# A change to a kernel

A Trainium2 kernel in raw Bass. Each change is traced through the code before it is run; then its result is given, and at the end why.

## The inputs

From the reference program:

~~~python
kernel_name = 'mk_gnn_preln_d2_gnn_r8_a3a6a4'
~~~

The reference program's inputs, by name, type and shape:

~~~text
x: float32 [2500, 1024]
src: int32 [40000]
dst: int32 [40000]
edge_weight: float32 [40000]
L0_gnn_W: float32 [1024, 1024]
L1_gnn_rms_w: float32 [1024]
L1_gnn_W_down: float32 [1024, 256]
L1_gnn_Wl: float32 [256, 256]
L1_gnn_Wr: float32 [256, 256]
L1_gnn_att: float32 [4, 64]
L1_gnn_W_up: float32 [256, 1024]
~~~

## The kernel

This version passes the check below. Parts that the changes do not touch are left out, as marked.

~~~python
from contextlib import ExitStack
import numpy as np
# ... lines 3 to 8 stand in the diff
AX = mybir.AxisListType
P = 128
NODES = 2500
EDGES = 40000
FEAT = 1024
HID = 256
HEADS = 4
HDIM = HID // HEADS
LN_EPS = 1e-5
RMS_EPS = 1e-6
SLOPE = 0.2
ROWS = 125
TILES = NODES // ROWS
PAIRS = TILES // 2
CHUNKS = 17
BLOCK = CHUNKS * P
EDGES_PAD = EDGES + BLOCK
MAX_BLOCKS = TILES * (EDGES // BLOCK + 2)
KF = FEAT // P
KH = HID // P
HALF = FEAT // 2
# ... lines 30 to 37 stand in the diff
GROUP = 4
GROUPS = TILES // GROUP
WROUND = 5
C_ID, C_IOTA, C_EDGE = 0, 128, 256
C_BASE = C_EDGE + EROW
C_NODE = C_BASE + TILES
# ... lines 44 to 60 left out
def gnn(nc, x, src, dst, edge_weight, w0, rms_w, w_down, wl, wr, att, w_up, const, out):
    ctx = ExitStack()
    with ctx:
        def sb(name, shape, dt=F32):
            return ctx.enter_context(nc.sbuf_tensor(name, shape, dt))
        def sem(name):
            return ctx.enter_context(nc.semaphore(name))
        def sems(name, n):
            return [sem(f"{name}{i}") for i in range(n)]
        h1_dram = nc.dram_tensor("h1_rows", (NODES, FEAT), F32, kind="Internal").ap()
        xl_dram = nc.dram_tensor("xl_rows", (NODES + 2 * ROWS, HID), F32, kind="Internal").ap()
        xr_dram = nc.dram_tensor("xr_rows", (NODES + 2 * ROWS, HID), F32, kind="Internal").ap()
        bank = ctx.enter_context(nc.psum_tensor("bank", [P, 8, 512], F32))
# ... lines 74 to 112 stand in the diff
        win = sb("win", [1, 4 * TILES], I32)
        rmsw_sb = sb("rmsw_sb", [P, KF])
        stats = sb("stats", [ROWS, GROUP, 2, 6])
        mv = sb("mv", [ROWS, GROUP, 2])
        sd = sb("sd", [ROWS, GROUP])
        sd2 = sb("sd2", [ROWS, GROUP])
# ... lines 119 to 129 stand in the diff
        m_run = sb("m_run", [ROWS, HEADS])
        m_new = sb("m_new", [ROWS, HEADS])
        m_neg = sb("m_neg", [ROWS, HEADS])
        m_part = sb("m_part", [ROWS, HEADS, NSEG])
        m_blk = sb("m_blk", [ROWS, HEADS])
        fade_in = sb("fade_in", [ROWS, HEADS])
        fade = sb("fade", [ROWS, HEADS])
        score = sb("score", [P, CHUNKS * HEADS])
# ... lines 138 to 144 stand in the diff
        s_dst_all = sem("dst_all_loaded")
        s_small = sem("small_weights_loaded")
        s_w0 = sem("w0_loaded")
        s_wready = sem("weights_prepared")
        s_x = sems("x_loaded", GROUPS)
        s_ends = sem("window_ends_found")
# ... lines 151 to 153 left out
        s_win = sem("windows_ready")
        s_var = sem("variance_ready")
        s_sd = sem("deviation_ready")
        s_nrm = sem("norm_ready")
        s_h = sem("h1_ready")
        s_hst = sems("h1_stored", GROUPS)
        s_edges = sems("edges_loaded", 2)
        s_srcfree = sems("src_used", 2)
# ... lines 162 to 167 stand in the diff
        d_tp = sem("agg_turned")
        d_tlo = sem("agg_turned_lo_copied")
        d_thi = sem("agg_turned_hi_copied")
        d_y = sem("layer0_ready")
        d_var = sem("variance2_ready")
        d_sd = sem("deviation2_ready")
# ... lines 174 to 179 stand in the diff
        d_htp = sem("h2_turned")
        d_hlo = sem("h2_turned_lo_copied")
        d_hhi = sem("h2_turned_hi_copied")
        d_xd = sem("down_ready")
        d_xds = sem("down_copied")
        d_xdt = sem("down_turned")
        d_xdts = sem("down_turned_copied")
        d_xlr = sem("xlr_ready")
        d_xlrs = sem("xlr_copied")
        s_xst = sems("xlr_stored", 2)
# ... lines 190 to 192 left out
        c_row = sem("dst_row_loaded")
# ... lines 194 to 220 left out
        s_tick = sem("wait_stands_alone")
        def wait_alone(eng, semaphore, value):
            eng.wait_ge(semaphore, value)
            eng.sem_inc(s_tick, 1)
        def by_rows(eng, pairs, done):
            for a, b in ((0, 112), (112, ROWS)):
# ... lines 227 to 232 stand in the diff
            return at
        def xlr_all_stored(eng):
            for p in range(2):
                eng.wait_ge(s_xst[p], 32 * (PAIRS + 1))
        @block.sync
        def _(sp):
            x_by_tile = x.rearrange("(t p) f -> p t f", p=ROWS)
            h1_by_tile = h1_dram.rearrange("(t p) f -> p t f", p=ROWS)
            def group(i):
# ... lines 242 to 252 stand in the diff
            sp.dma_start(att_row[:], att.rearrange("h d -> (h d)").partition_broadcast(ROWS)).then_inc(s_small, 16)
            sp.wait_ge(s_wready, 1)
            for h in range(HEADS):
                a = (h * HDIM) % P
                sp.dma_start(att_m[a:a + HDIM, h * HDIM // P, h:h + 1],
                             att[h:h + 1, :].rearrange("o d -> d o"),
                             allow_slow_non_contiguous=True).then_inc(s_small, 16)
# ... lines 260 to 269 stand in the diff
                    g0, g1, other = tile_blocks(sp, t)
                    first = sp.value_load(win[0:1, bass.ds(FIRST + t, 1)], min_val=0, max_val=EDGES)
                    with sp.Fori(g0, g1) as g:
                        e0 = nc.s_assert_within(first + (g - g0) * BLOCK, 0, EDGES)
                        sp.wait_ge(s_srcfree[par], g + 1)
                        wait_alone(sp, s_dstfree[par], g + 1)
                        for what, to in ((src, src_sb), (dst, dst_sb), (edge_weight, ew_sb)):
                            sp.dma_start(to[:, par, :], what[bass.ds(e0, BLOCK)].rearrange("(p c) -> p c", p=P)
                                         ).then_inc(s_edges[par], 16)
            xlr_all_stored(sp)
            with sp.Fori(0, PAIRS) as pair:
                for par in range(2):
                    t = pair * 2 + par
                    sp.wait_ge(c_xlrfree[par], pair + 1)
                    for i, what in enumerate((xl_dram, xr_dram)):
                        sp.dma_start(xlr_in[:, par, i, :], what[bass.ds(t * ROWS, ROWS)]).then_inc(c_xlr[par], 16)
                    g0, g1, other = tile_blocks(sp, t)
                    first = sp.value_load(win[0:1, bass.ds(FIRST + t, 1)], min_val=0, max_val=EDGES)
                    with sp.Fori(g0, g1) as g:
                        blk = g + other
                        e0 = nc.s_assert_within(first + (g - g0) * BLOCK, 0, EDGES)
                        sp.wait_ge(c_srcfree[par], g + 1)
                        wait_alone(sp, c_dstfree[par], g + 1)
                        for what, to in ((src, src_sb), (dst, dst_sb)):
# ... lines 294 to 300 stand in the diff
            pool.wait_ge(s_win, 1)
            for i in range(GROUPS):
                pool.wait_ge(s_hst[i], 32)
            with pool.Fori(0, PAIRS) as pair:
                for par in range(2):
                    g0, g1, other = tile_blocks(pool, pair * 2 + par)
                    with pool.Fori(g0, g1) as g:
# ... lines 308 to 317 stand in the diff
                for par in range(2):
                    g0, g1, other = tile_blocks(pool, pair * 2 + par)
                    with pool.Fori(g0, g1) as g:
                        pool.wait_ge(c_edges[par], 32 * (g + 1))
                        wait_alone(pool, c_xgfree[par], g + 1)
                        for s, (c0, n) in enumerate(SEGS):
                            for c in range(c0, c0 + n):
                                nc.gpsimd.indirect_dma_start(
                                    out=xg[par][:, c, :], out_offset=None, in_=xl_dram[0:NODES],
                                    in_offset=bass.IndirectOffsetOnAxis(ap=src_sb[:, par, c:c + 1], axis=0)).then_inc(c_gat[par][s], 16)
        @block.scalar
        def _(act):
            def sqrt_of(to, of, waits, value, done):
                act.wait_ge(waits, value)
                nc.scalar.activation(to, of, ACT.Sqrt).then_inc(done, 1)
            for i in range(GROUPS):
                sqrt_of(sd2[:], sd[:], s_var, i + 1, s_sd)
                act.wait_ge(s_nrm, i + 1)
                if i >= 2:
                    act.wait_ge(s_hst[i - 2], 32)
# ... lines 338 to 377 stand in the diff
                    t = pair * 2 + par
                    g0, g1, other = tile_blocks(act, t)
                    with act.Fori(g0, g1) as g:
                        blk = g + other
                        for s, (c0, n) in enumerate(SEGS):
                            ago = 4 * NSEG + 4 * (s - 1) if s >= 2 else 4 * NSEG if s == 0 else 4 * (NSEG - 1)
                            act.wait_ge(c_eb, blk * (4 * NSEG) + ago)
                            for h in range(KH):
                                act.wait_ge(c_msg, blk * (2 * NSEG) + 2 * s + h + 1)
                                nc.scalar.activation(act_t[s % 2][:, h, 0:n * P], bank[:, h + 6 * (s % 2), 0:n * P],
                                                     ACT.Relu, scale=1.0 - SLOPE).then_inc(c_rl, 1)
                        act.wait_ge(c_fin, blk + 1)
                        nc.scalar.activation(fade[:], fade_in[:], ACT.Exp).then_inc(c_fade, 1)
                        act.wait_ge(c_ec, blk + 1)
# ... lines 392 to 394 left out
                    nc.scalar.activation(attn_t[:], bank[:, 4, 0:KH * ROWS].rearrange("p (k n) -> p k n", k=KH),
                                         ACT.Copy).then_inc(c_ats, 1)
# ... lines 397 to 399 left out
        @block.vector
        def _(dve):
            V = nc.vector
            def norm(k, waits, value):
                dve.wait_ge(waits, value)
                V.reciprocal(rstd[:, 0:k], sd2[:, 0:k])
# ... lines 406 to 412 stand in the diff
                for s in (s_dstfree[p], c_dstfree[p], c_xlrfree[p], c_xgfree[p]):
                    dve.sem_inc(s, 1)
            dve.sem_inc(c_rowfree, 1)
            dve.sem_inc(c_ebfree, 2)
            for i in range(GROUPS):
                dve.wait_ge(s_x[i], 32)
# ... lines 419 to 422 left out
                if i:
                    dve.wait_ge(s_h, GROUP * i)
                for j in range(GROUP):
                    V.bn_aggr(mv[:, j, :], stats[:, j, :, :].rearrange("p a b -> p (a b)"))
                dve.drain()
                V.tensor_scalar(sd[:], mv[:, :, 1], LN_EPS, None, ALU.add).then_inc(s_var, 1)
                norm(GROUP, s_sd, i + 1).then_inc(s_nrm, 1)
# ... lines 430 to 451 stand in the diff
            dve.drain()
            V.tensor_scalar(wcol[:, 0:1], endc[:, 0:1], -1.0, NONE, ALU.mult, ALU.add)
            dve.drain()
            V.tensor_tensor(wcol[:, 1:2], endc[:, 1:2], wcol[:, 0:1], ALU.subtract)
            dve.drain()
            V.tensor_scalar(wcol[:, 1:2], wcol[:, 1:2], -1.0 - (BLOCK - 1) / 2, 1.0 / BLOCK, ALU.add, ALU.mult)
# ... lines 458 to 464 left out
            V.tensor_copy(win[:], bank[0:1, 3, 0:4 * TILES]).then_inc(s_win, 1)
            dve.wait_ge(s_small, 16 * (6 + HEADS))
            for k in range(KF):
                V.tensor_scalar(wd_sb[:, k, :], wd_sb[:, k, :], rmsw_sb[:, k:k + 1], None, ALU.mult)
            for h in range(HEADS):
# ... lines 470 to 511 stand in the diff
                for par in range(2):
                    t = pair * 2 + par
                    dve.wait_ge(c_xlr[par], 32 * (pair + 1))
                    V.tensor_tensor(self_a, xlr_in[:, par, 0, :], xlr_in[:, par, 1, :], ALU.add)
                    V.tensor_copy(acc[:, :, 0:HDIM], xlr_in[:, par, 0, :].rearrange("p (h d) -> p h d", h=HEADS))
# ... lines 517 to 523 left out
                    g0, g1, other = tile_blocks(dve, t)
                    with dve.Fori(g0, g1) as g:
                        blk = g + other
                        dve.drain()
                        dve.wait_ge(c_edges[par], 32 * (g + 1))
                        V.tensor_scalar(rel[:], dst_sb[:, par, :], cst[:, bass.ds(C_BASE + t, 1)], None, ALU.subtract)
                        dve.drain().then_inc(c_dstfree[par], 1)
                        dve.wait_ge(c_agg, blk + 1)
# ... lines 532 to 540 stand in the diff
                        dve.drain().then_inc(c_rowfree, 1)
                        def activated(s):
                            n = SEGS[s][1] * P
                            for h in range(KH):
                                dve.wait_ge(c_rl, blk * (2 * NSEG) + 2 * s + h + 1)
                                to = act_t[s % 2][:, h, 0:n]
# ... lines 547 to 549 left out
                        for s, (c0, n) in enumerate(SEGS):
                            if s + 1 < NSEG:
                                activated(s + 1)
                            for h in range(HEADS):
                                i = HEADS * s + h
                                dve.drain()
                                wait_alone(dve, c_eb, blk * (4 * NSEG) + 4 * NSEG + i + 1)
# ... lines 557 to 563 left out
                        dve.drain()
                        V.tensor_scalar(m_neg[:], m_new[:], -1.0, None, ALU.mult).then_inc(c_neg, 1)
                        V.tensor_tensor(fade_in[:], m_run[:], m_new[:], ALU.subtract).then_inc(c_fin, 1)
                        dve.drain()
                        V.tensor_copy(m_run[:], m_new[:])
# ... lines 569 to 575 stand in the diff
                        dve.wait_ge(c_fade, blk + 1)
                        V.tensor_tensor(acc[:], acc[:], fade[:].unsqueeze(2).to_broadcast(by_head), ALU.mult)
                        dve.drain()
                        dve.wait_ge(c_agg, blk + 2)
                        V.tensor_tensor(acc[:], acc[:], bank[:ROWS, 5, 0:HEADS * (HDIM + 1)].rearrange("p (h d) -> p h d", h=HEADS),
# ... lines 581 to 587 left out
                    V.tensor_tensor(attn[:].rearrange("p (h d) -> p h d", h=HEADS), acc[:, :, 0:HDIM],
                                    rden[:].unsqueeze(2).to_broadcast([ROWS, HEADS, HDIM]), ALU.mult).then_inc(c_attn, 1)
                    dve.drain().then_inc(c_xlrfree[par], 1)
                    dve.wait_ge(c_up, t + 1)
                    row = rows[:, bass.ds(t, 1), :].rearrange("p o f -> p (o f)")
                    V.tensor_tensor(row, row, bank[:ROWS, 6:8, :].rearrange("p a b -> p (a b)"), ALU.add).then_inc(c_out, 1)
        @block.tensor
        def _(pe):
            T = nc.tensor
# ... lines 597 to 605 left out
            for i in range(2):
                last = T.transpose(bank[:TILES, 2, i * P:(i + 1) * P], ends[:, i, :], ident)
            last.then_inc(s_endt, 1)
# ... lines 609 to 611 left out
            T.matmul(bank[0:1, 3, 3 * TILES:4 * TILES], wcol[:, 3:4], tri[:, 3 * TILES:], start=True, stop=True).then_inc(s_wrow, 1)
            pe.wait_ge(s_win, 1)
            pe.wait_ge(s_wready, 3)
            def turn(of, bank_no, k0, n, waits, value, done):
                pe.wait_ge(waits, value)
                for k in range(n):
# ... lines 618 to 669 stand in the diff
                    t = pair * 2 + par
                    g0, g1, other = tile_blocks(pe, t)
                    wait_alone(pe, c_xlr[par], 32 * (pair + 1))
                    with pe.Fori(g0, g1) as g:
                        blk = g + other
                        pe.wait_ge(c_oht, blk + 1)
                        def messages(s):
                            c0, n = SEGS[s]
                            pe.wait_ge(c_gat[par][s], 16 * n * (g + 1))
                            for h in range(KH):
                                ago = 2 * (s - 2) + h + 1 + 2 * NSEG if s >= 2 else 2 * (NSEG - 1 - s) + h + 1
                                pe.wait_ge(c_lr, blk * (2 * NSEG) + ago)
                                to = bank[:, h + 6 * (s % 2), :]
# ... lines 683 to 685 left out
                                T.matmul(to[:, 0:n * P], xlr_in[:, par, 1, h * P:(h + 1) * P],
                                         onehot_t[:, c0 * P:(c0 + n) * P], start=False, stop=True,
                                         skip_group_check=True).then_inc(c_msg, 1)
# ... lines 689 to 707 left out
                        for c in range(CHUNKS):
                            last = T.matmul(bank[:, 4, c * HEADS:(c + 1) * HEADS], onehot_t[:, c * P:(c + 1) * P], m_neg[:],
# ... lines 710 to 713 left out
                        for c in range(CHUNKS):
                            last = T.matmul(bank[:ROWS, 5, 0:HEADS * (HDIM + 1)], onehot[:, c, :],
# ... lines 716 to 742 left out
~~~

## The check

Each version is built for the chip and then run in the instruction-level simulator with its race detector on. The run must end, and the outputs must be finite and agree with the reference within bounds. A version can fail by a data race, a semaphore race, a deadlock, NaN or inf, wrong values, a read of memory that it has not written, or a refusal by the build. The simulator fills memory that was never written with NaN and refuses most reads of bytes that still belong to an earlier tile.

## Change 1, to the kernel above

~~~diff
--- before.py
+++ after.py
@@ -3,6 +3,7 @@
 import concourse.bass as bass
 from concourse import mybir
 F32 = mybir.dt.float32
+F32R = mybir.dt.float32r
 I32 = mybir.dt.int32
 ALU = mybir.AluOpType
 ACT = mybir.ActivationFunctionType
@@ -30,8 +31,9 @@
 EROW = -(-EDGES // P)
 SEGS = [(s, min(4, CHUNKS - s)) for s in range(0, CHUNKS, 4)]
 NSEG = len(SEGS)
-SLOTS = 6
+SLOTS = 5
 USES = [len(range(s, CHUNKS, SLOTS)) for s in range(SLOTS)]
+HI_SLOTS = 3
 BIG = 3.0e38
 NONE = float(EDGES + 1)
 MAGIC = float(3 << 22)
@@ -74,39 +76,10 @@
         rows = sb("rows", [ROWS, TILES, FEAT])
         cst = sb("cst", [P, C_END])
         wup_sb = sb("wup_sb", [P, KH, FEAT])
-        onehot = sb("onehot", [P, CHUNKS, ROWS])
-        mask = sb("mask", [ROWS, BLOCK])
-        u = sb("u", [P, 14336])
-        w0_sb = u[:, 0:KF * FEAT].rearrange("p (k n) -> p k n", k=KF)
-        ring = u[:, 8192:8192 + SLOTS * FEAT].rearrange("p (s n) -> p s n", s=SLOTS)
-        h_out = [u[:ROWS, a:a + GROUP * FEAT].rearrange("p (s n) -> p s n", s=GROUP) for a in (8192, 0)]
-        XGW = CHUNKS * HID
-        xg = [u[:, i * XGW:(i + 1) * XGW].rearrange("p (c n) -> p c n", c=CHUNKS) for i in range(2)]
-        act_t = [u[:, 2 * XGW + i * 1024:2 * XGW + (i + 1) * 1024].rearrange("p (h n) -> p h n", h=KH) for i in range(2)]
-        dst_row = u[:, 2 * XGW + 2048:2 * XGW + 2048 + BLOCK].bitcast(I32)
-        xlr_in = u[:ROWS, 13312:13312 + 1024].rearrange("p (a i n) -> p a i n", a=2, i=2)
-        hit = u[:, 4096:4096 + WROUND * EROW].rearrange("p (t e) -> p t e", t=WROUND)
-        hit_edge = u[:, 6144:6144 + WROUND * EROW].rearrange("p (t e) -> p t e", t=WROUND)
-        v = sb("v", [P, CHUNKS * HEADS * (HDIM + 1)])
-        wd_sb = v[:, 0:KF * HID].rearrange("p (k n) -> p k n", k=KF)
-        wlr_sb = v[:, 2048:2048 + KH * 512].rearrange("p (k n) -> p k n", k=KH)
-        msg = v[:, :].rearrange("p (c n) -> p c n", n=HDIM + 1)
-        q = sb("q", [P, 3072])
-        agg_sb = q[:ROWS, 0:FEAT]
-        t_sb = q[:, 1024:1024 + KF * ROWS].rearrange("p (k n) -> p k n", k=KF)
-        h2_sb = q[:ROWS, 2048:2048 + FEAT]
-        onehot_t = q[:ROWS, 0:BLOCK]
-        junk = q[:ROWS, 2176:2176 + 512]
-        self_a = junk[:, 0:HID]
-        self_b = junk[:, HID:]
-        dst_all = q[:, 0:EROW].bitcast(I32)
-        tile_of = q[:, 512:512 + EROW]
-        edge_down = q[:, 1024:1024 + EROW]
         src_sb = sb("src_sb", [P, 2, CHUNKS], I32)
         dst_sb = sb("dst_sb", [P, 2, CHUNKS], I32)
         ew_sb = sb("ew_sb", [P, 2, CHUNKS])
         rel = sb("rel", [P, CHUNKS])
-        zeros = sb("zeros", [1, 512])
         ends = sb("ends", [P, 2, TILES])
         endc = sb("endc", [TILES, 2])
         wcol = sb("wcol", [TILES, 4])
@@ -119,11 +92,9 @@
         rstd = sb("rstd", [ROWS, GROUP])
         nmr = sb("nmr", [ROWS, GROUP])
         ss = sb("ss", [ROWS, 1])
+        squares = sb("squares", [ROWS, FEAT], mybir.dt.bfloat16)
         ssv = sb("ssv", [ROWS, 1])
         rr = sb("rr", [ROWS, 1])
-        xd_sb = sb("xd_sb", [ROWS, HID])
-        xdt_sb = sb("xdt_sb", [P, KH, ROWS])
-        xlr_out = sb("xlr_out", [ROWS, 2, 2, HID])
         att_m = sb("att_m", [P, KH, HEADS])
         att_rep = sb("att_rep", [P, HEADS, ROWS])
         att_row = sb("att_row", [ROWS, HID])
@@ -138,7 +109,44 @@
         acc = sb("acc", [ROWS, HEADS, HDIM + 1])
         den = sb("den", [ROWS, HEADS])
         rden = sb("rden", [ROWS, HEADS])
-        attn, attn_t = xd_sb, xdt_sb
+        with ExitStack() as first_layer:
+            def sb1(name, shape, dt=F32):
+                return first_layer.enter_context(nc.sbuf_tensor(name, shape, dt))
+            w0_sb = sb1("w0_sb", [P, KF, FEAT])
+            wd_sb = sb1("wd_sb", [P, KF, HID])
+            wlr_sb = sb1("wlr_sb", [P, KH, 2 * HID])
+            ring = sb1("ring", [P, SLOTS, FEAT], F32R)
+            hi_sb = sb1("hi_sb", [P, HI_SLOTS, FEAT], F32R)
+            onehot_r = sb1("onehot_r", [P, CHUNKS, ROWS], F32R)
+            agg_sb = sb1("agg_sb", [ROWS, FEAT])
+            h2_sb = sb1("h2_sb", [ROWS, FEAT])
+            aggt_sb = sb1("aggt_sb", [P, KF, ROWS])
+            h2t_sb = sb1("h2t_sb", [P, KF, ROWS])
+            xd_sb = sb1("xd_sb", [ROWS, HID])
+            xdt_sb = sb1("xdt_sb", [P, KH, ROWS])
+            xlr_out = sb1("xlr_out", [ROWS, 2, 2, HID])
+            h_out = [w0_sb[:ROWS, a:a + GROUP, :] for a in (0, GROUP)]
+        with ExitStack() as windows:
+            windows.enter_context(nc.sbuf_tensor("below_windows", [P, KF * FEAT + KF * HID + KH * 2 * HID], F32))
+            def sbw(name, shape, dt=F32):
+                return windows.enter_context(nc.sbuf_tensor(name, shape, dt))
+            dst_all = sbw("dst_all", [P, EROW], I32)
+            tile_of = sbw("tile_of", [P, EROW])
+            edge_down = sbw("edge_down", [P, EROW])
+            hit = sbw("hit", [P, WROUND, EROW])
+            hit_edge = sbw("hit_edge", [P, WROUND, EROW])
+        xg = [sb(f"xg{i}", [P, CHUNKS, HID]) for i in range(2)]
+        msg = sb("msg", [P, CHUNKS * HEADS, HDIM + 1])
+        act_t = [sb(f"act_t{i}", [P, KH, 512]) for i in range(2)]
+        onehot = sb("onehot", [P, CHUNKS, ROWS])
+        onehot_t = sb("onehot_t", [ROWS, BLOCK])
+        mask = sb("mask", [ROWS, BLOCK])
+        dst_row = sb("dst_row", [P, BLOCK], I32)
+        junk = sb("junk", [ROWS, 512])
+        self_a, self_b = junk[:, 0:HID], junk[:, HID:]
+        xlr_in = sb("xlr_in", [ROWS, 2, 2, HID])
+        attn = sb("attn", [ROWS, HID])
+        attn_t = sb("attn_t", [P, KH, ROWS])
         ident = cst[:, C_ID:C_ID + P]
         iota = cst[:, C_IOTA:C_IOTA + P]
         s_cst = sem("cst_loaded")
@@ -162,6 +170,8 @@
         s_dstfree = sems("dst_used", 2)
         s_gat = sems("h1_gathered", SLOTS)
         s_oh = sem("onehot_ready")
+        s_hi = sem("upper_part_ready")
+        s_lo = sem("lower_part_ready")
         s_mm = sem("chunk_added")
         d_acc = sem("agg_ready")
         d_agg = sem("agg_copied")
@@ -174,6 +184,7 @@
         d_nrm = sem("norm2_ready")
         d_h2 = sem("h2_ready")
         d_ss = sem("squares_summed")
+        d_squares = sem("square_sum_used")
         d_sm = sem("mean_square_ready")
         d_rms = sem("rms_ready")
         d_rr = sem("rms_inverse_ready")
@@ -227,6 +238,32 @@
                 to, of = pairs(a, b)
                 eng.dma_start(to, of).then_inc(done, 16)
         block = ctx.enter_context(nc.Block())
+        ACC, TP, Y = (0, 6), 2, 4
+        def row_half(t, n):
+            return rows[:, bass.ds(t, 1), n * HALF:(n + 1) * HALF]
+        def stored_before(t):
+            return 32 * (t // 2 + 1)
+        def before(c, n):
+            return c - n + CHUNKS + 1 if c >= n else max(range(c, CHUNKS, n)) + 1
+        def first_layer_tiles(eng, chunk, between, tile_end):
+            def tile(t, par, last, last2):
+                g0, g1, other = tile_blocks(eng, t)
+                for c in range(CHUNKS):
+                    chunk(t, par, g0, g0 + other, c, True)
+                    between(c, t, par, last, last2)
+                with eng.If(g1 - g0 - 1):
+                    with eng.Fori(g0 + 1, g1) as g:
+                        for c in range(CHUNKS):
+                            chunk(t, par, g, g + other, c, False)
+                tile_end(t)
+            for t in range(2):
+                tile(t, t, t > 0, False)
+            with eng.Fori(1, PAIRS) as pair:
+                for par in range(2):
+                    tile(pair * 2 + par, par, True, True)
+            for t in (TILES, TILES + 1):
+                for c in range(CHUNKS):
+                    between(c, t, t % 2, t == TILES, True)
         def tile_blocks(eng, t):
             at = [eng.value_load(win[0:1, bass.ds(o + t, 1)], min_val=0, max_val=MAX_BLOCKS)
                   for o in (OWN0, OWN1, OTHER)]
@@ -242,11 +279,11 @@
                 return slice(i * GROUP, (i + 1) * GROUP)
             by_rows(sp, lambda a, b: (rows[a:b, group(0), :], x_by_tile[a:b, group(0)]), s_x[0])
             sp.dma_start(cst[:], const).then_inc(s_cst, 16)
-            sp.dma_start(dst_all, dst[0:P * EROW].rearrange("(p e) -> p e", p=P)).then_inc(s_dst_all, 16)
+            sp.dma_start(dst_all[:], dst[0:P * EROW].rearrange("(p e) -> p e", p=P)).then_inc(s_dst_all, 16)
             for i in range(1, GROUPS):
                 by_rows(sp, lambda a, b: (rows[a:b, group(i), :], x_by_tile[a:b, group(i)]), s_x[i])
             sp.dma_start(rmsw_sb[:], rms_w.rearrange("(k p) -> p k", p=P), allow_slow_non_contiguous=True).then_inc(s_small, 16)
-            sp.dma_start(wd_sb, w_down.rearrange("(k p) n -> p k n", p=P)).then_inc(s_small, 16)
+            sp.dma_start(wd_sb[:], w_down.rearrange("(k p) n -> p k n", p=P)).then_inc(s_small, 16)
             sp.dma_start(wlr_sb[:, :, 0:HID], wl.rearrange("(k p) n -> p k n", p=P)).then_inc(s_small, 16)
             sp.dma_start(wlr_sb[:, :, HID:], wr.rearrange("(k p) n -> p k n", p=P)).then_inc(s_small, 16)
             sp.dma_start(wup_sb[:], w_up.rearrange("(k p) n -> p k n", p=P)).then_inc(s_small, 16)
@@ -260,10 +297,10 @@
             for i in range(GROUPS):
                 sp.wait_ge(s_h, GROUP * (i + 1))
                 by_rows(sp, lambda a, b: (h1_by_tile[a:b, group(i)], h_out[i % 2][a:b]), s_hst[i])
-            for i in range(1, GROUPS, 2):
+            for i in range(GROUPS):
                 sp.wait_ge(s_hst[i], 32)
+            sp.dma_start(w0_sb[:], w0.rearrange("(k p) n -> p k n", p=P)).then_inc(s_w0, 16)
             sp.wait_ge(s_win, 1)
-            sp.dma_start(w0_sb, w0.rearrange("(k p) n -> p k n", p=P)).then_inc(s_w0, 16)
             with sp.Fori(0, PAIRS) as pair:
                 for par in range(2):
                     t = pair * 2 + par
@@ -294,7 +331,7 @@
                             sp.dma_start(to[:, par, :], what[bass.ds(e0, BLOCK)].rearrange("(p c) -> p c", p=P)
                                          ).then_inc(c_edges[par], 16)
                         sp.wait_ge(c_rowfree, blk + 1)
-                        sp.dma_start(dst_row, dst[bass.ds(e0, BLOCK)].partition_broadcast(P)).then_inc(c_row, 16)
+                        sp.dma_start(dst_row[:], dst[bass.ds(e0, BLOCK)].partition_broadcast(P)).then_inc(c_row, 16)
             sp.wait_ge(s_outst, 32 * TILES)
         @block.gpsimd
         def _(pool):
@@ -308,10 +345,9 @@
                         blk = g + other
                         wait_alone(pool, s_edges[par], 48 * (g + 1))
                         for c in range(CHUNKS):
-                            before = c - SLOTS + CHUNKS if c >= SLOTS else max(range(c, CHUNKS, SLOTS))
-                            wait_alone(pool, s_mm, CHUNKS * blk + before + 1)
+                            wait_alone(pool, s_mm, CHUNKS * blk + before(c, SLOTS))
                             nc.gpsimd.indirect_dma_start(
-                                out=ring[:, c % SLOTS, :], out_offset=None, in_=h1_dram,
+                                out=ring[:, c % SLOTS, :].bitcast(F32), out_offset=None, in_=h1_dram,
                                 in_offset=bass.IndirectOffsetOnAxis(ap=src_sb[:, par, c:c + 1], axis=0)).then_inc(s_gat[c % SLOTS], 16)
             xlr_all_stored(pool)
             with pool.Fori(0, PAIRS) as pair:
@@ -338,40 +374,57 @@
                 for j in range(GROUP):
                     nc.scalar.activation(h_out[i % 2][:, j, :], rows[:, i * GROUP + j, :], ACT.Relu,
                                          bias=nmr[:, j:j + 1], scale=rstd[:, j:j + 1]).then_inc(s_h, 1)
+            act.wait_ge(s_win, 1)
             act.wait_ge(s_wready, 2)
             for par in range(2):
                 for i, what in enumerate((xl_dram, xr_dram)):
                     act.dma_start(what[NODES + par * ROWS:NODES + (par + 1) * ROWS], xlr_out[:, par, i, :]).then_inc(s_xst[par], 16)
-            with act.Fori(0, PAIRS) as pair:
-                for par in range(2):
-                    t = pair * 2 + par
-                    act.wait_ge(d_acc, t + 1)
+            def chunk(t, par, g, blk, c, first):
+                slot = c % SLOTS
+                act.wait_ge(s_gat[slot], blk * (16 * USES[slot]) + 16 * (c // SLOTS + 1))
+                act.wait_ge(s_mm, CHUNKS * blk + before(c, HI_SLOTS))
+                nc.scalar.activation(hi_sb[:, c % HI_SLOTS, :], ring[:, slot, :].bitcast(F32), ACT.Copy,
+                                     scale=ew_sb[:, par, c:c + 1]).then_inc(s_hi, 1)
+            def turned(of, to, done):
+                nc.scalar.activation(to, bank[:, of, 0:4 * ROWS].rearrange("p (k n) -> p k n", k=4), ACT.Copy).then_inc(done, 1)
+            def between(c, t, par, last, last2):
+                a, b, was = t - 1, t - 2, 1 - par
+                if last and c == 0:
+                    act.wait_ge(d_acc, a + 1)
                     for n in range(2):
-                        nc.scalar.activation(agg_sb[:, n * HALF:(n + 1) * HALF], bank[:ROWS, n, :], ACT.Copy).then_inc(d_agg, 1)
-                    act.wait_ge(d_tp, 2 * t + 2)
-                    nc.scalar.activation(t_sb[:, KF // 2:, :], bank[:, 3, 0:4 * ROWS].rearrange("p (k n) -> p k n", k=4),
-                                         ACT.Copy).then_inc(d_thi, 1)
-                    sqrt_of(sd2[:, 0:1], sd[:, 0:1], d_var, t + 1, d_sd)
-                    act.wait_ge(d_nrm, t + 1)
+                        nc.scalar.activation(agg_sb[:, n * HALF:(n + 1) * HALF], bank[:ROWS, ACC[was] + n, :], ACT.Copy).then_inc(d_agg, 1)
+                if last2 and c == 1:
+                    act.wait_ge(d_nrm, b + 1)
                     for n in range(2):
-                        nc.scalar.activation(h2_sb[:, n * HALF:(n + 1) * HALF], rows[:, bass.ds(t, 1), n * HALF:(n + 1) * HALF],
+                        nc.scalar.activation(h2_sb[:, n * HALF:(n + 1) * HALF], row_half(b, n),
                                              ACT.Relu, bias=nmr[:, 0:1], scale=rstd[:, 0:1]).then_inc(d_h2, 1)
+                if last and c == 3:
+                    act.wait_ge(d_tp, 2 * a + 2)
+                    turned(TP + 1, aggt_sb[:, KF // 2:, :], d_thi)
+                if last2 and c == 4:
                     act.drain()
-                    nc.scalar.activation(agg_sb, h2_sb, ACT.Square, accum_out=ss[:]).then_inc(d_ss, 1)
-                    act.wait_ge(d_htp, 2 * t + 2)
-                    nc.scalar.activation(t_sb[:, KF // 2:, :], bank[:, 3, 0:4 * ROWS].rearrange("p (k n) -> p k n", k=4),
-                                         ACT.Copy).then_inc(d_hhi, 1)
-                    sqrt_of(sd2[:, 1:2], ssv[:], d_sm, t + 1, d_rms)
-                    act.wait_ge(d_rr, t + 1)
-                    act.wait_ge(d_xd, t + 1)
-                    nc.scalar.activation(xd_sb[:], bank[:ROWS, 6, 0:HID], ACT.Copy, scale=rr[:]).then_inc(d_xds, 1)
-                    act.wait_ge(d_xlr, t + 1)
-                    act.wait_ge(s_xst[par], 32 * (pair + 1))
-                    nc.scalar.activation(xlr_out[:, par, :, :], bank[:ROWS, 7, :].rearrange("p (i n) -> p i n", i=2),
+                    act.wait_ge(d_squares, b + 1)
+                    nc.scalar.activation(squares[:], h2_sb[:], ACT.Square, accum_out=ss[:]).then_inc(d_ss, 1)
+                if last2 and c == 5:
+                    act.wait_ge(d_htp, 2 * b + 2)
+                    turned(TP + 1, h2t_sb[:, KF // 2:, :], d_hhi)
+                    sqrt_of(sd2[:, 1:2], ssv[:], d_sm, b + 1, d_rms)
+                if last2 and c == 7:
+                    act.wait_ge(d_rr, b + 1)
+                    act.wait_ge(d_xd, b + 1)
+                    nc.scalar.activation(xd_sb[:], bank[:ROWS, ACC[was], 0:HID], ACT.Copy, scale=rr[:]).then_inc(d_xds, 1)
+                if last2 and c == 10:
+                    act.wait_ge(d_xlr, b + 1)
+                    act.wait_ge(s_xst[par], stored_before(b))
+                    nc.scalar.activation(xlr_out[:, par, :, :], bank[:ROWS, ACC[was], :].rearrange("p (i n) -> p i n", i=2),
                                          ACT.Copy).then_inc(d_xlrs, 1)
-                    act.wait_ge(d_xlrs, t + 1)
+                if last2 and c == 11:
+                    act.wait_ge(d_xlrs, b + 1)
                     for i, what in enumerate((xl_dram, xr_dram)):
-                        act.dma_start(what[bass.ds(t * ROWS, ROWS)], xlr_out[:, par, i, :]).then_inc(s_xst[par], 16)
+                        act.dma_start(what[bass.ds(b * ROWS, ROWS)], xlr_out[:, par, i, :]).then_inc(s_xst[par], 16)
+                if last and c == CHUNKS - 1:
+                    sqrt_of(sd2[:, 0:1], sd[:, 0:1], d_var, a + 1, d_sd)
+            first_layer_tiles(act, chunk, between, lambda t: None)
             xlr_all_stored(act)
             with act.Fori(0, PAIRS) as pair:
                 for par in range(2):
@@ -406,7 +459,6 @@
                 dve.drain()
                 return V.scalar_tensor_tensor(nmr[:, 0:k], mv[:, 0:k, 0], -1.0, rstd[:, 0:k], ALU.mult, ALU.mult)
             V.memset(att_m[:], 0.0)
-            V.memset(zeros[:], 0.0)
             dve.drain().then_inc(s_wready, 1)
             V.memset(xlr_out[:], 0.0).then_inc(s_wready, 1)
             for p in range(2):
@@ -430,22 +482,21 @@
             dve.wait_ge(s_cst, 16)
             dve.wait_ge(s_dst_all, 16)
             edge_up = cst[:, C_EDGE:C_EDGE + EROW]
-            V.tensor_scalar(tile_of, dst_all, (ROWS - 1) / 2, 1.0 / ROWS, ALU.subtract, ALU.mult)
-            V.tensor_scalar(edge_down, edge_up, -1.0, NONE + 1, ALU.mult, ALU.add)
+            V.tensor_scalar(tile_of[:], dst_all[:], (ROWS - 1) / 2, 1.0 / ROWS, ALU.subtract, ALU.mult)
+            V.tensor_scalar(edge_down[:], edge_up, -1.0, NONE + 1, ALU.mult, ALU.add)
             dve.drain()
-            V.tensor_scalar(tile_of, tile_of, MAGIC, MAGIC, ALU.add, ALU.subtract)
-            dve.wait_ge(s_hst[0], 32)
+            V.tensor_scalar(tile_of[:], tile_of[:], MAGIC, MAGIC, ALU.add, ALU.subtract)
             shape = [P, WROUND, EROW]
             for r in range(TILES // WROUND):
                 t0 = r * WROUND
                 dve.drain()
-                V.tensor_tensor(hit, tile_of.unsqueeze(1).to_broadcast(shape),
+                V.tensor_tensor(hit[:], tile_of[:].unsqueeze(1).to_broadcast(shape),
                                 iota[:, t0:t0 + WROUND].unsqueeze(2).to_broadcast(shape), ALU.is_equal)
-                for i, number in enumerate((edge_down, edge_up)):
-                    dve.drain()
-                    V.tensor_tensor(hit_edge, hit, number.unsqueeze(1).to_broadcast(shape), ALU.mult)
-                    dve.drain()
-                    V.tensor_reduce(ends[:, i, t0:t0 + WROUND], hit_edge, AX.X, ALU.max)
+                for i, number in enumerate((edge_down[:], edge_up)):
+                    dve.drain()
+                    V.tensor_tensor(hit_edge[:], hit[:], number.unsqueeze(1).to_broadcast(shape), ALU.mult)
+                    dve.drain()
+                    V.tensor_reduce(ends[:, i, t0:t0 + WROUND], hit_edge[:], AX.X, ALU.max)
             dve.drain().then_inc(s_ends, 1)
             dve.wait_ge(s_endt, 1)
             V.tensor_reduce(endc[:], bank[:TILES, 2, 0:2 * P].rearrange("p (i n) -> p i n", i=2), AX.X, ALU.max)
@@ -470,42 +521,54 @@
                 V.tensor_copy(att_rep[:, h, :], att_m[:, h * HDIM // P, h:h + 1].to_broadcast([P, ROWS]))
             dve.drain().then_inc(s_wready, 1)
             dve.wait_ge(s_win, 1)
-            with dve.Fori(0, PAIRS) as pair:
-                for par in range(2):
-                    t = pair * 2 + par
-                    g0, g1, other = tile_blocks(dve, t)
-                    with dve.Fori(g0, g1) as g:
-                        blk = g + other
-                        dve.drain()
-                        dve.wait_ge(s_edges[par], 48 * (g + 1))
-                        V.tensor_scalar(rel[:], dst_sb[:, par, :], cst[:, bass.ds(C_BASE + t, 1)], None, ALU.subtract)
-                        dve.drain()
-                        for c in range(CHUNKS):
-                            dve.wait_ge(s_mm, CHUNKS * blk + c + 1)
-                            V.tensor_scalar(onehot[:, c, :], iota[:, 0:ROWS], rel[:, c:c + 1], ew_sb[:, par, c:c + 1],
-                                            ALU.is_equal, ALU.mult).then_inc(s_oh, 1)
-                        dve.drain().then_inc(s_dstfree[par], 1)
-                    dve.wait_ge(d_tp, 2 * t + 1)
-                    V.tensor_copy(t_sb[:, 0:KF // 2, :], bank[:, 2, 0:4 * ROWS].rearrange("p (k n) -> p k n", k=4)).then_inc(d_tlo, 1)
-                    dve.wait_ge(d_y, t + 1)
-                    row = rows[:, bass.ds(t, 1), :].rearrange("p o f -> p (o f)")
-                    V.tensor_tensor(row, row, bank[:ROWS, 4:6, :].rearrange("p a b -> p (a b)"), ALU.add)
+            def chunk(t, par, g, blk, c, first):
+                if c == 0:
+                    dve.drain()
+                    dve.wait_ge(s_edges[par], 48 * (g + 1))
+                    V.tensor_scalar(rel[:], dst_sb[:, par, :], cst[:, bass.ds(C_BASE + t, 1)], None, ALU.subtract)
+                    dve.drain()
+                dve.wait_ge(s_mm, CHUNKS * blk + c + 1)
+                V.tensor_scalar(onehot_r[:, c, :], iota[:, 0:ROWS], rel[:, c:c + 1], None, ALU.is_equal).then_inc(s_oh, 1)
+                dve.wait_ge(s_hi, CHUNKS * blk + c + 1)
+                raw = ring[:, c % SLOTS, :]
+                V.scalar_tensor_tensor(raw, raw.bitcast(F32), ew_sb[:, par, c:c + 1], hi_sb[:, c % HI_SLOTS, :].bitcast(F32),
+                                       ALU.mult, ALU.subtract).then_inc(s_lo, 1)
+                if c == CHUNKS - 1:
+                    dve.drain().then_inc(s_dstfree[par], 1)
+            def turned(of, to, k, done):
+                V.tensor_copy(to, bank[:, of, 0:k * ROWS].rearrange("p (k n) -> p k n", k=k)).then_inc(done, 1)
+            def between(c, t, par, last, last2):
+                a, b, was = t - 1, t - 2, 1 - par
+                if last2 and c == 0:
+                    norm(1, d_sd, b + 1).then_inc(d_nrm, 1)
+                if last and c == 2:
+                    dve.wait_ge(d_tp, 2 * a + 1)
+                    turned(TP, aggt_sb[:, 0:KF // 2, :], 4, d_tlo)
+                if last2 and c == 4:
+                    dve.wait_ge(d_htp, 2 * b + 1)
+                    turned(TP, h2t_sb[:, 0:KF // 2, :], 4, d_hlo)
+                    dve.wait_ge(d_ss, b + 1)
+                    V.tensor_scalar(ssv[:], ss[:], 1.0 / FEAT, RMS_EPS, ALU.mult, ALU.add).then_inc(d_sm, 1)
+                    dve.drain().then_inc(d_squares, 1)
+                if last2 and c == 6:
+                    dve.wait_ge(d_rms, b + 1)
+                    V.reciprocal(rr[:], sd2[:, 1:2]).then_inc(d_rr, 1)
+                if last2 and c == 8:
+                    dve.wait_ge(d_xdt, b + 1)
+                    turned(ACC[was] + 1, xdt_sb[:], KH, d_xdts)
+                if last and c == CHUNKS - 1:
+                    dve.wait_ge(d_y, a + 1)
+                    row = rows[:, bass.ds(a, 1), :].rearrange("p o f -> p (o f)")
+                    V.tensor_tensor(row, row, bank[:ROWS, Y:Y + 2, :].rearrange("p a b -> p (a b)"), ALU.add)
                     dve.drain()
                     for n in range(2):
-                        V.bn_stats(stats[:, 0, n, :], rows[:, bass.ds(t, 1), n * HALF:(n + 1) * HALF].rearrange("p o f -> p (o f)"))
+                        V.bn_stats(stats[:, 0, n, :], row_half(a, n).rearrange("p o f -> p (o f)"))
                     dve.drain()
                     V.bn_aggr(mv[:, 0, :], stats[:, 0, :, :].rearrange("p a b -> p (a b)"))
                     dve.drain()
                     V.tensor_scalar(sd[:, 0:1], mv[:, 0, 1:2], LN_EPS, None, ALU.add).then_inc(d_var, 1)
-                    norm(1, d_sd, t + 1).then_inc(d_nrm, 1)
-                    dve.wait_ge(d_htp, 2 * t + 1)
-                    V.tensor_copy(t_sb[:, 0:KF // 2, :], bank[:, 2, 0:4 * ROWS].rearrange("p (k n) -> p k n", k=4)).then_inc(d_hlo, 1)
-                    dve.wait_ge(d_ss, t + 1)
-                    V.tensor_scalar(ssv[:], ss[:], 1.0 / FEAT, RMS_EPS, ALU.mult, ALU.add).then_inc(d_sm, 1)
-                    dve.wait_ge(d_rms, t + 1)
-                    V.reciprocal(rr[:], sd2[:, 1:2]).then_inc(d_rr, 1)
-                    dve.wait_ge(d_xdt, t + 1)
-                    V.tensor_copy(xdt_sb[:], bank[:, 2, 0:KH * ROWS].rearrange("p (k n) -> p k n", k=KH)).then_inc(d_xdts, 1)
+            dve.sem_inc(d_squares, 1)
+            first_layer_tiles(dve, chunk, between, lambda t: None)
             xlr_all_stored(dve)
             by_head = [ROWS, HEADS, HDIM + 1]
             with dve.Fori(0, PAIRS) as pair:
@@ -532,9 +595,9 @@
                         V.tensor_tensor(onehot[:], iota[:, 0:ROWS].unsqueeze(1).to_broadcast([P, CHUNKS, ROWS]),
                                         rel[:].unsqueeze(2).to_broadcast([P, CHUNKS, ROWS]), ALU.is_equal).then_inc(c_oh, 1)
                         dve.wait_ge(c_row, 16 * (blk + 1))
-                        dst_by_chunk = dst_row[:ROWS].rearrange("n (p c) -> n c p", c=CHUNKS)
+                        dst_by_chunk = dst_row[:ROWS, :].rearrange("n (p c) -> n c p", c=CHUNKS)
                         node = cst[:ROWS, bass.ds(C_NODE + t, 1)]
-                        V.tensor_scalar(onehot_t.rearrange("n (c p) -> n c p", p=P), dst_by_chunk, node, None,
+                        V.tensor_scalar(onehot_t[:].rearrange("n (c p) -> n c p", p=P), dst_by_chunk, node, None,
                                         ALU.is_equal).then_inc(c_oht, 1)
                         V.tensor_scalar(mask[:].rearrange("n (c p) -> n c p", p=P), dst_by_chunk, node, -BIG,
                                         ALU.not_equal, ALU.mult)
@@ -569,7 +632,7 @@
                         dve.wait_ge(c_e, blk + 1)
                         V.tensor_scalar(score[:], bank[:, 4, 0:CHUNKS * HEADS], 30.0, None, ALU.min).then_inc(c_ec, 1)
                         dve.wait_ge(c_p, blk + 1)
-                        V.tensor_tensor(msg[:, :, 0:HDIM], xg[par].rearrange("p c (h d) -> p (c h) d", h=HEADS),
+                        V.tensor_tensor(msg[:, :, 0:HDIM], xg[par][:].rearrange("p c (h d) -> p (c h) d", h=HEADS),
                                         msg[:, :, HDIM:HDIM + 1].to_broadcast([P, CHUNKS * HEADS, HDIM]),
                                         ALU.mult).then_inc(c_pm, 1)
                         dve.drain().then_inc(c_xgfree[par], 1)
@@ -618,52 +681,58 @@
                     last = T.transpose(bank[:, bank_no, k * ROWS:(k + 1) * ROWS], of[:, (k0 + k) * P:(k0 + k + 1) * P],
                                        ident[:ROWS, :ROWS])
                 last.then_inc(done, 1)
-            with pe.Fori(0, PAIRS) as pair:
-                for par in range(2):
-                    t = pair * 2 + par
-                    g0, g1, other = tile_blocks(pe, t)
+            def chunk(t, par, g, blk, c, first):
+                pe.wait_ge(s_oh, CHUNKS * blk + c + 1)
+                for part, ready in ((hi_sb[:, c % HI_SLOTS, :], s_hi), (ring[:, c % SLOTS, :], s_lo)):
+                    pe.wait_ge(ready, CHUNKS * blk + c + 1)
                     for n in range(2):
-                        T.matmul(bank[:ROWS, n, :], zeros[:, 0:ROWS], zeros[:, :], start=True, stop=False, skip_group_check=True)
-                    with pe.Fori(g0, g1) as g:
-                        blk = g + other
-                        for c in range(CHUNKS):
-                            slot = c % SLOTS
-                            pe.wait_ge(s_gat[slot], blk * (16 * USES[slot]) + 16 * (c // SLOTS + 1))
-                            pe.wait_ge(s_oh, CHUNKS * blk + c + 1)
-                            for n in range(2):
-                                last = T.matmul(bank[:ROWS, n, :], onehot[:, c, :], ring[:, slot, n * HALF:(n + 1) * HALF],
-                                                start=False, stop=False, skip_group_check=True)
-                            last.then_inc(s_mm, 1)
-                        pe.sem_inc(s_srcfree[par], 1)
-                    for n in range(2):
-                        last = T.matmul(bank[:ROWS, n, :], zeros[:, 0:ROWS], zeros[:, :], start=False, stop=True, skip_group_check=True)
-                    last.then_inc(d_acc, 1)
-                    for i in range(2):
-                        turn(agg_sb, 2 + i, 4 * i, 4, d_agg, 2 * t + 1 + i, d_tp)
-                    pe.wait_ge(s_w0, 16)
-                    for k in range(KF):
+                        last = T.matmul(bank[:ROWS, ACC[par] + n, :], onehot_r[:, c, :], part[:, n * HALF:(n + 1) * HALF],
+                                        start=first and c == 0 and ready is s_hi, stop=c == CHUNKS - 1 and ready is s_lo,
+                                        skip_group_check=True)
+                last.then_inc(s_mm, 1)
+                if c == CHUNKS - 1:
+                    pe.sem_inc(s_srcfree[par], 1)
+            def between(c, t, par, last, last2):
+                a, b, was = t - 1, t - 2, 1 - par
+                if last and c in (1, 2):
+                    turn(agg_sb, TP + c - 1, 4 * (c - 1), 4, d_agg, 2 * a + c, d_tp)
+                if last2 and c == 3:
+                    if last:
+                        pe.wait_ge(d_tlo, a + 1)
+                    turn(h2_sb, TP, 0, 4, d_h2, 2 * b + 1, d_htp)
+                if last2 and c == 4:
+                    if last:
+                        pe.wait_ge(d_thi, a + 1)
+                    turn(h2_sb, TP + 1, 4, 4, d_h2, 2 * b + 2, d_htp)
+                if last2 and c in (5, 6):
+                    wait_alone(pe, *((d_hlo, b + 1) if c == 5 else (d_hhi, b + 1)))
+                    for k in range(4 * (c - 5), 4 * (c - 5) + 4):
+                        mm = T.matmul(bank[:ROWS, ACC[was], 0:HID], h2t_sb[:, k, :], wd_sb[:, k, :], start=k == 0,
+                                      stop=k == KF - 1, skip_group_check=True)
+                    if c == 6:
+                        mm.then_inc(d_xd, 1)
+                if last2 and c == 8:
+                    turn(xd_sb, ACC[was] + 1, 0, KH, d_xds, b + 1, d_xdt)
+                if last2 and c == 9:
+                    pe.wait_ge(d_xdts, b + 1)
+                    for k in range(KH):
+                        mm = T.matmul(bank[:ROWS, ACC[was], :], xdt_sb[:, k, :], wlr_sb[:, k, :], start=k == 0, stop=k == KH - 1)
+                    mm.then_inc(d_xlr, 1)
+                if last:
+                    for k in {7: (0,), 8: (1,), 9: (2,), 10: (3,), 11: (4,), 12: (5,), 13: (6, 7)}.get(c, ()):
                         if k == 0:
-                            pe.wait_ge(d_tlo, t + 1)
-                        if k == KF // 2:
-                            pe.wait_ge(d_thi, t + 1)
+                            pe.wait_ge(s_w0, 16)
+                            if not last2:
+                                wait_alone(pe, d_tlo, a + 1)
+                                wait_alone(pe, d_thi, a + 1)
                         for n in range(2):
-                            last = T.matmul(bank[:ROWS, 4 + n, :], t_sb[:, k, :], w0_sb[:, k, n * HALF:(n + 1) * HALF],
-                                            start=k == 0, stop=k == KF - 1)
-                    last.then_inc(d_y, 1)
-                    for i in range(2):
-                        turn(h2_sb, 2 + i, 4 * i, 4, d_h2, 2 * t + 1 + i, d_htp)
-                    for k in range(KF):
-                        if k == 0:
-                            pe.wait_ge(d_hlo, t + 1)
-                        if k == KF // 2:
-                            pe.wait_ge(d_hhi, t + 1)
-                        last = T.matmul(bank[:ROWS, 6, 0:HID], t_sb[:, k, :], wd_sb[:, k, :], start=k == 0, stop=k == KF - 1)
-                    last.then_inc(d_xd, 1)
-                    turn(xd_sb, 2, 0, KH, d_xds, t + 1, d_xdt)
-                    pe.wait_ge(d_xdts, t + 1)
-                    for k in range(KH):
-                        last = T.matmul(bank[:ROWS, 7, :], xdt_sb[:, k, :], wlr_sb[:, k, :], start=k == 0, stop=k == KH - 1)
-                    last.then_inc(d_xlr, 1)
+                            mm = T.matmul(bank[:ROWS, Y + n, :], aggt_sb[:, k, :], w0_sb[:, k, n * HALF:(n + 1) * HALF],
+                                          start=k == 0, stop=k == KF - 1, skip_group_check=True)
+                        if k == KF - 1:
+                            mm.then_inc(d_y, 1)
+            def tile_end(t):
+                pe.drain().then_inc(d_acc, 1)
+            first_layer_tiles(pe, chunk, between, tile_end)
             xlr_all_stored(pe)
             with pe.Fori(0, PAIRS) as pair:
                 for par in range(2):
~~~

### Trace

1. Hunks in order.
- F32R is added; SLOTS goes 6 to 5 (USES 4,4,3,3,3); HI_SLOTS = 3.
- The overlays `u`, `v`, `q` and `zeros` go. `squares` (bf16) is added. A scoped `first_layer` set, a scoped `windows` set and layer-2 buffers follow.
- Semaphores s_hi, s_lo and d_squares are added. ACC=(0,6), TP=2, Y=4 replace banks 0-7. `first_layer_tiles` is new.
- sp: w0 now loads after all s_hst and before s_win. pool: the gather goes through `.bitcast(F32)`, guarded by `before(c, SLOTS)`.
- ACT, DVE and PE: layer 1 is rewritten as chunk/between, lagging by one tile (a) and two tiles (b).
- Layer 2: handles gain `[:]`.

2. Does SBUF still fit? Removed per partition: onehot 8500, mask 8704, u 57344, v 17680, q 12288, zeros 2048, xd 1024, xdt 1000, xlr_out 4096, together 112684. Added in `first_layer`: w0 32768, wd 8192, wlr 4096, ring 20480, hi 12288, onehot_r 8500, agg and h2 8192, aggt and h2t 8000, xd 1024, xdt 1000, xlr_out 4096, together 108636; `squares` adds 2048, giving 110684. That is 2000 bytes below a version that built. Layer 2 sums to 34816+17680+8192+8500+8704·3+2048+4096+1024+1000 = 103468, lower still. Space closes.

3. Overlays. `below_windows` is 8192+2048+1024 words = 45056 bytes, exactly w0+wd+wlr. The windows set adds 3·1252+2·6260 = 16276, ending at 61332, inside ring (45056..65536). Who writes ring first? The pool gather, after `pool.wait_ge(s_win, 1)`, and s_win comes after the last read of hit and hit_edge. wd and wlr, loaded early, lie below. h_out is in w0: `for i in range(GROUPS): sp.wait_ge(s_hst[i], 32)` precedes the w0 load, so every store has read its bytes. The dropped `dve.wait_ge(s_hst[0], 32)` protected hit against h_out, which no longer overlap.

4. Layer 2 lies over layer 1. Each engine's layer 2 begins with `xlr_all_stored`, 32·11 on each parity: 32 initial plus 32 for each of 10 tiles. The last store (b=19) follows d_xlr, which follows the last matmuls, transposes and gathers. Closed by that wait.

5. Ring and hi slots. s_mm evidently starts at 17, as the kept `s_mm, CHUNKS * blk + c + 1` needs. With n=5: c=0 gives max(0,5,10,15)+1 = 16 in the previous block; c=2 gives 13; c=16 gives 16-5+18 = 29, chunk 11 of this block. With n=3: c=0 gives 16, c=1 gives 17, c=2 gives 15, c=3 gives 18 (chunk 0). Each names the last user of the slot. The PE reads both parts before `last.then_inc(s_mm, 1)`. DVE rewrites ring in place after s_hi, so ACT has read it; it reads hi before s_lo, which precedes s_mm. s_gat has one transfer in flight per slot.

6. Edge buffers. ACT now reads ew_sb. Can sp overwrite it? s_dstfree comes from DVE's drain after `dve.wait_ge(s_hi, ...)` for chunk 16, hence after ACT's reads. For src_sb, PE has waited s_hi for every chunk, and s_hi follows s_gat, before `pe.sem_inc(s_srcfree[par], 1)`. ACT's own view of ew_sb is ordered by s_gat, issued after `s_edges`.

7. Accumulation. Tile t writes banks ACC[par] and +1. start is true only in the first block, chunk 0, hi part, once per bank; M=125 touches four quadrants. The PSUM rule says such a matmul clears the bank's bits over the quadrants it writes and overwrites, so the zero matmuls are not needed. Later blocks have start False. A tile needs at least one block; 2000 or so edges per 125 nodes gives that. With one block, `If(g1 - g0 - 1)` is skipped.

8. Reuse of ACC[was]. In tile t: ACT copies agg at c=0; PE turns wait d_agg 2a+1 and 2a+2 at c=1,2; xd is written there at c=5,6; ACT reads it at c=7; PE waits d_xds at c=8 before using bank +1, then d_xdts at c=9 before xlr. ACT reads xlr at c=10 and waits d_xlrs at c=11. Tile t+1 starts on this bank only after s_hi of its chunk 0, issued after that wait. For t=20, was=1 names bank 6, tile 19; for t=21 bank 0, last read at t=19. Ordered.

9. TP and Y. Bank 2: agg at c=1, DVE copy at c=2, h2 at c=3 behind `d_tlo`, DVE copy at c=4, PE waits d_hlo at c=5. Bank 3 likewise with d_thi and d_hhi. At t=21 `last` is false, but t=20 already waited. Y is written at c=7..13 and added to rows by DVE at c=16 followed by drains; the next Y write is behind s_oh of the next tile, or at t=20 behind d_h2 of b=18, itself behind d_nrm. No overlap of readers and writers.

10. Deadlock? First trip t=1: PE c=1 needs d_agg from ACT c=0, which needs d_acc 1 from tile 0's drain. DVE c=2 needs d_tp 1; ACT c=3 needs d_tp 2; PE c=7 needs d_tlo and d_thi. Tile t≥2: DVE c=0 norm needs d_sd from ACT c=16 of the previous tile, which needs d_var, then d_y from PE c=13. ACT chunk 16 needs chunk 13 only, and PE increments s_mm before its between step. Inside: PE c=4 → ACT c=5; ACT c=4 → d_ss → DVE c=4 → d_sm → ACT c=5 → d_rms → DVE c=6 → ACT c=7 → PE c=8 → DVE c=8 → PE c=9 → ACT c=10. Run-ahead limits (hi 3 chunks) hold: ACT at c=10 has needed only chunk 7. No cycle. d_squares begins at 1, so ACT's b+1 is met for b=0.

11. Small state. stored_before(b) for b=0 is 32, b=18 is 320: initial plus nine pairs. rstd/nmr are rewritten only after d_sd, later on ACT than their reads. agg_sb is rewritten after ACT itself waited d_tp 2a+2. ss is protected by d_squares. sd2 columns 0 and 1 are separate.

12. New operands. Matmul stationary and moving are both F32R; hi, lo and onehot_r are each written by compute instructions with F32R output. The DMA page says a float32r destination always casts; issued from GpSimd a cast would be allowed, and the bitcast avoids it. Output is 512 fp32, one bank. Is an odd M=125, or a 500-byte chunk pitch, legal? Addresses are 4-byte aligned as SBUF alignment requires; the Trainium skill does not say anything stricter for float32r, though its PSUM page mentions float32r at M=70. A residual doubt. Precision: raw·w − hi is fed as a second part, so reduced mantissa is largely recovered; edges outside a tile have a zero one-hot against finite rows.

13. Weighing. No unordered pair, missing increment or cycle appears. The riskiest new access is the in-place lower part in ring against the gather that refills it, closed by `wait_alone(pool, s_mm, CHUNKS * blk + before(c, SLOTS))`. What could still refuse it is a float32r shape rule or the allocator. A pass is expected.

Verdict before the run: it passes the check (chance of passing: 77 in 100).

### Result

The version passed the check.

## Why change 1 passed

A near version read memory that it had not written, or went out of bounds:

~~~text
RuntimeError: Attempt to read data for sbuf tensor win (id: 16) accessed memory that's uninitialized
~~~

From that version to this one:

~~~diff
--- before.py
+++ after.py
@@ -301,4 +301,5 @@
                 sp.wait_ge(s_hst[i], 32)
             sp.dma_start(w0_sb[:], w0.rearrange("(k p) n -> p k n", p=P)).then_inc(s_w0, 16)
+            sp.wait_ge(s_win, 1)
             with sp.Fori(0, PAIRS) as pair:
                 for par in range(2):
@@ -374,4 +375,5 @@
                     nc.scalar.activation(h_out[i % 2][:, j, :], rows[:, i * GROUP + j, :], ACT.Relu,
                                          bias=nmr[:, j:j + 1], scale=rstd[:, j:j + 1]).then_inc(s_h, 1)
+            act.wait_ge(s_win, 1)
             act.wait_ge(s_wready, 2)
             for par in range(2):
~~~

The easiest place to break was the first read of `win`. `tile_blocks` loads its loop bounds with `eng.value_load(win[0:1, ...])`. DVE writes those bytes late, with `V.tensor_copy(win[:], ...).then_inc(s_win, 1)`.

In the kernel before the change, ACT printed no read of `win` before layer 2, behind `xlr_all_stored`. `first_layer_tiles(act, ...)` now makes ACT call `tile_blocks` in layer 1. `act.wait_ge(s_wready, 2)` does not order this: its two increments come from a drain and a memset at the start of DVE's program. Only the third `s_wready` increment follows the `win` copy. The added `act.wait_ge(s_win, 1)` closes it.

On the sync queue `sp.wait_ge(s_win, 1)` moves below the w0 load but stays ahead of `tile_blocks(sp, t)`. The `s_hst` waits above it follow norms that DVE does before the window work, so they do not replace it. Pool, DVE and PE each keep their own wait on `s_win`.

The near version lacked exactly these two waits, and its message names `win` as uninitialized. It does not name the reader; sync or ACT are the likely ones. The rule, no read before the write is signalled, comes from the code and the message.

The trace in hindsight. The forecast was right. One printed step is false in part: step 3 says that the dropped `dve.wait_ge(s_hst[0], 32)` protected `hit` against `h_out`, but in the old `u` they did not overlap (`hit` and `hit_edge` began at words 4096 and 6144 and were 1565 words each; `h_out` held words 0 to 4095 and 8192 to 12287). Dropping the wait is safe in the new layout all the same. Steps 5, 8 and 10 settle the new slots, banks and waits; their counts (16, 13, 29 and 18, and chunk 7 at ACT's chunk 10) recount correctly, as do step 2's 112684, 110684 and 103468 bytes.

The gap is ACT's new read of `win`. Step 1 notes that w0 loads "before s_win", but no step asks which engines newly call `tile_blocks`, and step 13 names the ring refill as the riskiest access instead. Neither of the two waits that the near version lacked was tested.

Step 5's start of 17 for `s_mm` rests on left-out lines; step 7's "2000 or so edges" per tile assumes an even spread. The pass settles step 12's float32r doubt for the build and simulator only; chip not run.

To carry over. When a restructuring makes an engine run a loop whose bounds come from a table in SBUF, check that this engine's own queue waits on the table's ready semaphore before its first `value_load`. An earlier wait on another semaphore counts only if its increments follow the table's write.
